# A change to a kernel

A Trainium2 kernel in raw Bass. Each change is traced through the code before it is run; then its result is given, and at the end why.

## The kernel

This version passes the check below. Parts that the changes do not touch are left out, as marked.

~~~python
import concourse.bass as bass
from concourse import mybir
from contextlib import ExitStack
F32 = mybir.dt.float32
BF16 = mybir.dt.bfloat16
F32R = mybir.dt.float32r
I32 = mybir.dt.int32
ALU = mybir.AluOpType
ACT = mybir.ActivationFunctionType
AX = mybir.AxisListType
P = 128
NODES = 6250
D = 256
BK = 112
NB = 56
NP = NB * BK
EDGES = 106250
G = 15
T = NB * G
Q = 14
PB = NB // Q
J = T // Q
CAP = P * J
KB = NB // Q
GN = KB * BK
TR = P + 1
NROW = 1 + Q * TR
E = 8
HEADS = 8
MH = D // HEADS
BIG = 1.0e30
ROUND = 12582912.0
NONE = 4.0e6
CW = 2 * (P + 1)
HALVES = [(0, 8), (8, 15)]
# ... lines 36 to 42 stand in the diff
        self.buffers, self.ahead = buffers, ahead
        self.dim = width // heads
        self.table = width + 8
        self.row = width + 2 * heads
        self.den = width
        self.max = width + heads
        self.act_heads = act_heads
L1 = Layer("l1", 8, 512, 4, 2, 12)
L2 = Layer("l2", 1, 256, 1, 3, 6)
# ... lines 52 to 72 stand in the diff
        return ins
    def done(self):
        self.eng.wait_ge(self.sem, self.base + self.n)
    def block(self, n, per):
        self.base, self.n, self.per = n * per, 0, per
    def end(self):
        assert self.n == self.per, (self.n, self.per)
def broad(ap, n):
    return ap.unsqueeze(len(ap.shape)).to_broadcast([*ap.shape, n])
class Scope:
    def __init__(self, nc, tag):
        self.nc, self.tag, self.stack, self.held = nc, tag, ExitStack(), []
    def __enter__(self):
        self.stack.__enter__()
        return self
    def __exit__(self, *a):
        out = self.stack.__exit__(*a)
        if self.held and a[0] is None:
            self.nc.clear_and_free_semaphores(self.held)
            self.nc.all_engine_barrier()
        return out
    def sb(self, name, shape, dt=F32):
        return self.stack.enter_context(self.nc.sbuf_tensor(f"{self.tag}_{name}", shape, dt))
    def ps(self, name, shape, dt=F32):
        return self.stack.enter_context(self.nc.psum_tensor(f"{self.tag}_{name}", shape, dt))
    def sem(self, name):
        self.held.append(self.nc.alloc_semaphore(f"{self.tag}_{name}"))
        return self.held[-1]
    def sems(self, name, n=2):
        return [self.sem(f"{name}{i}") for i in range(n)]
    def block(self):
# ... lines 104 to 124 stand in the diff
        mv = s.sb("mv", [BK, NB, 2])
        sd = s.sb("sd", [BK, NB])
        rstd = s.sb("rstd", [BK, NB])
        xn = s.sb("xn", [BK, 2, D])
# ... lines 129 to 162 stand in the diff
            sp.wait_ge(blanked, 1)
            starts = a["starts"].rearrange("(p c t) h -> p c (t h)", p=P, c=GB)
# ... lines 165 to 175 stand in the diff
            sp.wait_ge(xt_out[1], 16 * (NB // 2))
        @block.gpsimd
        def _(pool):
# ... lines 179 to 312 stand in the diff
        nc.gpsimd.indirect_dma_start(
            out=starts, out_offset=bass.IndirectOffsetOnAxis(ap=k.index[:, 0, n:n + 1], axis=0),
            in_=k.er[:, n, 0:width], in_offset=None, bounds_check=P * T - 1, oob_is_err=False).then_inc(done, 16)
def index_pass(nc, a, k):
    with Scope(nc, "at") as s:
        ones = s.sb("ones", [P, P])
        below = s.sb("below", [NB, NB])
        four = s.sb("four", [NB, 3, Q])
        cum = s.sb("cum", [NB, BK])
        rsb = s.sb("rsb", [NB, P])
        lead = s.sb("lead", [NB, 1])
        seg = s.sb("seg", [P, 6, Q])
        v = s.sb("v", [P, 6, Q])
        inc = s.sb("inc", [P, 6, Q])
        exc = s.sb("exc", [P, 6, Q])
        c1 = s.sb("c1", [P, Q])
        mk = s.sb("mk", [P, 2, Q, Q])
        red = s.sb("red", [P, 4, Q])
        pos = s.sb("pos", [P, Q])
        tmp = s.sb("tmp", [P, 4, Q])
        over = s.sb("over", [P, Q])
        own_len = s.sb("own_len", [P, Q])
        own_at = s.sb("own_at", [P, Q])
        ali_at = s.sb("ali_at", [P, Q])
# ... lines 337 to 344 left out
        par = s.sb("par", [P, 3, Q], I32)
        piece = s.sb("piece", [Q, 3, Q])
        lone = s.sb("lone", [Q, 2])
        ali_i = s.sb("ali_i", [Q, 1], I32)
        piece_ready, piece_in = s.sem("piece_ready"), s.sem("piece_in")
# ... lines 350 to 361 left out
        took = s.sb("took", [P, 4, Q, J], I32)
        at_i = s.sb("at_i", [P, J], I32)
        at = s.sb("at", [P, J])
# ... lines 365 to 367 left out
        dst = s.sb("dst", [P, Q, J])
        own = s.sb("own", [P, Q])
        open_ = s.sb("open", [P, Q])
        inner = s.sb("inner", [P, 1])
        shift = s.sb("shift", [P, P])
# ... lines 373 to 375 left out
        p_s = s.ps("p_s", [P, 512])
        p_r = s.ps("p_r", [P, 512])
        p_n = s.ps("p_n", [P, 512])
        p_o = [s.ps(f"p_o{i}", [P, 512]) for i in range(4)]
        step, sum_asked, summed = s.sem("step"), s.sem("sum_asked"), s.sem("summed")
        turn_asked, turned, index_ready, scattered = s.sem("turn_asked"), s.sem("turned"), s.sem("index_ready"), s.sem("scattered")
# ... lines 382 to 385 left out
        def take(eng, i, pad, done):
            for q in range(Q):
                first = eng.value_load(par[0:1, i, q:q + 1], min_val=0, max_val=(Q + 1) * CAP)
                for j, edges in enumerate(pad):
                    eng.dma_start(took[:, 2 * j + i, q, :],
                                  edges[bass.ds(first, CAP)].rearrange("(p j) -> p j", p=P)).then_inc(done, 16)
        @block.sync
        def _(sp):
            sp.wait_ge(par_ready, 1)
            take(sp, 0, (k.dst_pad, k.src_pad), taken)
            sp.wait_ge(taken, 16 * 2 * Q)
        @block.gpsimd
        def _(pool):
            nc.gpsimd.iota(at_i[:, :], [[1, J]], base=0, channel_multiplier=J).then_inc(iota_made, 1)
            pool.wait_ge(index_ready, 1)
            scatter_starts(nc, k, pool, a["starts"], 8, None, scattered)
            pool.wait_ge(piece_ready, 1)
            nc.gpsimd.indirect_dma_start(out=k.ali_dst[:, :], out_offset=None, in_=k.dst_pad.unsqueeze(1),
                                         in_offset=bass.IndirectOffsetOnAxis(ap=ali_i[:, 0:1], axis=0)).then_inc(piece_in, 16)
# ... lines 405 to 407 left out
        def _(act):
            act.wait_ge(par_ready, 1)
            take(act, 1, (k.dst_pad, k.src_pad), taken2)
            act.wait_ge(taken2, 16 * 2 * Q)
        @block.vector
        def _(dve):
            c = Steps(dve, step)
# ... lines 415 to 417 left out
            def across(x):
                return x.unsqueeze(1).to_broadcast([P, Q, Q])
            c(V.memset(ones[:, :], 1.0))
            c(V.tensor_scalar(below[:, :], k.iota[0:NB, 0:NB], k.iop[0:NB, 0:1], None, ALU.is_gt))
            c(V.tensor_scalar(four[:, 0, :], k.iota[0:NB, 0:Q], -float(KB), k.iop[0:NB, 0:1], ALU.mult, ALU.add))
            c(V.memset(seg[:, :, :], 1.0))
            c(V.tensor_scalar(iopm[:, :], k.iop[:, :], -1.0, None, ALU.add))
            c.done()
            c(V.memset(seg[:, :, 0:1], 0.0))
            c(V.tensor_scalar(four[:, 1, :], four[:, 0, :], 0.0, None, ALU.is_ge))
            c(V.tensor_scalar(four[:, 2, :], four[:, 0, :], float(KB - 1), None, ALU.is_le))
            c(V.tensor_scalar(shift[:, :], k.iota[:, :], iopm[:, 0:1], None, ALU.is_equal))
            c(V.tensor_scalar(inner[:, :], k.iop[:, :], float(P - 1), None, ALU.is_lt))
            c.done()
            c(V.tensor_tensor(four[:, 1, :], four[:, 1, :], four[:, 2, :], ALU.mult))
            c(V.tensor_tensor_scan(cum[:, :], ones[0:NB, 0:BK], k.hist[:, :], 0.0, ALU.mult, ALU.add))
            c.done()
            V.tensor_copy(rsb[:, :], cum[:, BK - 1:BK].to_broadcast([NB, P])).then_inc(sum_asked, 1)
# ... lines 436 to 438 left out
            c(V.tensor_scalar(c1[:, :], p_s[:, 16:16 + Q], -float(CAP), None, ALU.add))
            c.done()
            c(V.tensor_scalar(cum[:, :], cum[:, :], lead[:, 0:1], None, ALU.add))
            c(V.tensor_scalar(v[:, 2, :], c1[:, :], 0.0, None, ALU.max))
            c(V.tensor_scalar(v[:, 3, :], c1[:, :], 0.0, None, ALU.is_equal))
# ... lines 444 to 447 left out
            c(V.tensor_tensor(edge[:, 0, :], cum[:, :], k.hist[:, :], ALU.subtract))
            c(V.tensor_scalar(edge[:, 1, :], cum[:, :], -1.0, None, ALU.add))
            c.done()
            flat = "p a q -> p (a q)"
            c(V.tensor_tensor_scan(inc[:, :, :].rearrange(flat), seg[:, :, :].rearrange(flat), v[:, :, :].rearrange(flat),
                                   0.0, ALU.mult, ALU.add))
            c.done()
            c(V.tensor_tensor(exc[:, :, :], inc[:, :, :], v[:, :, :], ALU.subtract))
            c.done()
            dn, up, small, big = v[:, 1, :], v[:, 2, :], v[:, 4, :], v[:, 5, :]
            c(V.tensor_tensor(mk[:, 0, :, :], broad(exc[:, 1, :], Q), across(inc[:, 2, :]), ALU.is_lt))
# ... lines 459 to 461 left out
            c(V.tensor_tensor(mk[:, 0, :, :], mk[:, 0, :, :], broad(small, Q), ALU.mult))
# ... lines 463 to 466 left out
            c(V.tensor_reduce(red[:, 0, :], over_last(mk[:, 0, :, :]), AX.X, ALU.add))
            c(V.tensor_reduce(red[:, 1, :], mk[:, 0, :, :], AX.X, ALU.add))
            c(V.tensor_tensor(mk[:, 1, :, :], mk[:, 0, :, :], broad(dn, Q), ALU.mult))
            c.done()
            c(V.tensor_reduce(red[:, 2, :], over_last(mk[:, 1, :, :]), AX.X, ALU.add))
            c(V.tensor_tensor(tmp[:, 0, :], exc[:, 4, :], red[:, 1, :], ALU.subtract))
# ... lines 473 to 479 left out
            c(V.tensor_tensor(over[:, :], red[:, 2, :], inc[:, 2, :], ALU.subtract))
            c(V.tensor_tensor(own_at[:, :], red[:, 2, :], exc[:, 2, :], ALU.subtract))
# ... lines 482 to 520 left out
            V.memset(ones[:, 0:1], 1.0).then_inc(par_ready, 1)
# ... lines 522 to 587 left out
            dve.wait_ge(turned, 1)
# ... lines 589 to 591 left out
            V.memset(ones[:, 0:1], 1.0).then_inc(index_ready, 1)
# ... lines 593 to 605 left out
            V.memset(ones[:, 0:1], 1.0).then_inc(piece_ready, 1)
            dve.wait_ge(piece_ready, 1)
# ... lines 608 to 655 left out
        def _(pe):
# ... lines 657 to 662 left out
            last.then_inc(turned, 1)
            pe.wait_ge(own_ready, 1)
            nc.tensor.matmul(p_n[:, 0:Q], shift[:, :], dst[:, :, 0], start=True, stop=True).then_inc(shifted, 1)
# ... lines 666 to 669 left out
class Mixing:
    HALF = NB // 2
    def __init__(self, nc, a, k, s, tails, stored):
        self.nc, self.a, self.k, self.tails = nc, a, k, tails
        self.wkv = s.sb("wkv", [P, 2, 512])
        self.wq = s.sb("wq", [P, 2, D])
        self.wproj = s.sb("wproj", [P, 2, D])
        self.bproj = s.sb("bproj", [1, D])
        self.one = s.sb("one", [1, BK])
        self.zero = s.sb("zero", [P, CW])
        self.xt = s.sb("xt", [P, 2, 2, BK])
        self.low = s.sb("low", [P, 512])
        self.exps = s.sb("exps", [P, 512])
        self.kphi = s.sb("kphi", [BK, D])
        self.vext = s.sb("vext", [BK, 2, P + 1])
        self.qt = s.sb("qt", [P, 2 * BK])
        self.cbd = s.sb("cbd", [P, 2, P])
        self.ksum = s.sb("ksum", [P, 2, 4])
        self.q = s.sb("q", [P, 2, 2 * BK])
        self.x = s.sb("x", [BK, 2, D])
        self.den = s.sb("den", [BK, 8])
        self.att = s.sb("att", [BK, D])
        self.att_t = s.sb("att_t", [P, 2 * BK])
        self.res = s.sb("res", [BK, 2, D])
        self.p_kv, self.p_q, self.p_c = s.ps("p_kv", [P, 512]), s.ps("p_q", [P, 512]), s.ps("p_c", [P, 512])
        self.loaded, self.zeroed, self.step = s.sem("qkv_loaded"), s.sem("zeroed"), s.sem("ctx_step")
        self.xt_in, self.projected = s.sems("xt_in"), s.sem("projected")
        self.low_ready, self.exp_ready = s.sem("low_ready"), s.sem("exp_ready")
        self.phi_ready, self.q_kept, self.q_out = s.sem("phi_ready"), s.sem("q_kept"), s.sem("q_out")
        self.ctx_added, self.ctx_ready, self.ctx_spread = s.sem("ctx_added"), s.sem("ctx_ready"), s.sem("ctx_spread")
        self.q_in, self.x_in, self.den_step = s.sems("q_in"), s.sems("x_in"), s.sem("den_step")
        self.ad_ready, self.att_ready, self.turned = s.sem("ad_ready"), s.sem("att_ready"), s.sem("att_turned")
        self.att_kept, self.o_ready, self.res_ready = s.sem("att_kept"), s.sem("o_ready"), s.sem("res_ready")
        self.res_out = s.sems("res_out")
# ... lines 704 to 706 left out
    def sync_first(self, sp):
        a = self.a
        sp.dma_start(self.wkv[:, :, :], a["wkv"].rearrange("(k p) n -> p k n", p=P)).then_inc(self.loaded, 16)
        sp.dma_start(self.wq[:, :, :], a["wq"].rearrange("(k p) n -> p k n", p=P)).then_inc(self.loaded, 16)
        sp.dma_start(self.wproj[:, :, :], a["wproj"].rearrange("(k p) n -> p k n", p=P)).then_inc(self.loaded, 16)
        sp.dma_start(self.bproj[:, :], a["bproj"]).then_inc(self.loaded, 16)
        for t in (0, 1):
            self.load_turned(sp, t)
    def load_turned(self, sp, t):
        wait(sp, self.projected, t - 1)
        sp.dma_start(self.xt[:, t % 2, :, :].rearrange("p m v -> p (m v)"),
                     self.k.turned[:, t * 2 * BK:(t + 1) * 2 * BK]).then_inc(self.xt_in[t % 2], 16)
    def load_query(self, sp, t):
# ... lines 720 to 722 left out
        sp.dma_start(self.x[:, t % 2, :], self.a["x"][t * BK:(t + 1) * BK, :]).then_inc(self.x_in[t % 2], 16)
# ... lines 724 to 743 left out
    def vector_first(self, dve):
# ... lines 745 to 747 left out
        nc.vector.memset(self.zero[:, :], 0.0).then_inc(self.zeroed, 1)
# ... lines 749 to 762 left out
    def spread(self, dve):
# ... lines 764 to 768 left out
        for m in range(2):
            at = m * (P + 1)
# ... lines 771 to 775 left out
        nc.vector.memset(self.zero[:, 0:1], 0.0).then_inc(self.ctx_spread, 1)
    def quotient(self, dve, t):
# ... lines 778 to 784 left out
        nc.vector.tensor_tensor(self.att[:, :].rearrange("p (h e) -> p h e", h=HEADS),
                                self.p_kv[0:BK, 0:D].rearrange("p (h e) -> p h e", h=HEADS),
                                broad(self.den[:, :], MH), ALU.mult).then_inc(self.att_ready, 1)
    def residual(self, dve, t):
        nc = self.nc
        dve.wait_ge(self.o_ready, t + 1)
        dve.wait_ge(self.x_in[t % 2], t // 2 * 16 + 16)
# ... lines 792 to 822 left out
    def turn(self, act, t):
        act.wait_ge(self.turned, t + 1)
        wait(act, self.o_ready, t)
        self.nc.scalar.copy(self.att_t[:, :], self.p_q[:, 0:2 * BK]).then_inc(self.att_kept, 1)
# ... lines 827 to 838 left out
    def project(self, pe, t):
        nc = self.nc
        if t == 0:
            pe.wait_ge(self.loaded, 16 * 4)
            pe.wait_ge(self.zeroed, 1)
            nc.tensor.matmul(self.p_c[:, 0:CW], self.zero[:, 0:P], self.zero[:, :], start=True, stop=False,
                             skip_group_check=True)
        pe.wait_ge(self.xt_in[t % 2], t // 2 * 16 + 16)
        wait(pe, self.q_kept, t)
        for kt in range(2):
# ... lines 849 to 854 left out
    def context(self, pe, t):
# ... lines 856 to 861 left out
        if t == NB - 1:
            nc.tensor.matmul(self.p_c[:, 0:CW], self.zero[:, 0:P], self.zero[:, :], start=False, stop=True,
                             skip_group_check=True).then_inc(self.ctx_ready, 1)
# ... lines 865 to 875 left out
    def turn_back(self, pe, t):
# ... lines 877 to 880 left out
        last.then_inc(self.turned, 1)
    def output(self, pe, t):
# ... lines 883 to 888 left out
        nc.tensor.matmul(self.p_c[0:BK, 0:D], self.one[:, :], self.bproj[:, :], start=False, stop=True).then_inc(self.o_ready, 1)
# ... lines 890 to 940 left out
class Tails:
    def __init__(self, nc, a, k, L, s, sums):
        self.nc, self.k, self.L, self.tails = nc, k, L, sums
        H, R, W = L.heads, L.row, L.width
        self.fin = s.sb("fin", [P, R])
        self.chain = s.sb("chain", [H, 2, P])
        self.gm = s.sb("gm", [P, H])
        self.dd = s.sb("dd", [P, 2, H])
        self.ss = s.sb("ss", [P, 2, H])
        self.ts = s.sb("ts", [P, W + H])
        self.tl = s.sb("tl", [P, R])
        self.cr = s.sb("cr", [P, R])
        self.cb = s.sb("cb", [P, R])
        self.sel = s.sb("sel", [P, P])
        self.none = s.sb("none", [1, R])
        self.p_w = s.ps("p_w", [P, 512])
        self.p_x = s.ps("p_x", [P, 512])
        self.step, self.scan_step = s.sem("tail_step"), s.sem("scan_step")
        self.kept, self.turned, self.scanned, self.back = s.sem("fin_kept"), s.sem("max_turned"), s.sem("max_scanned"), s.sem("max_back")
        self.exp_asked, self.exp_done = s.sem("exp_asked"), s.sem("exp_done")
        self.asked, self.summed, self.ready = s.sem("tail_asked"), s.sem("tail_summed"), s.sem("tail_ready")
        self.spread, self.cb_ready = s.sem("carry_spread"), s.sem("cb_ready")
        self.out, self.none_set = s.sem("tail_out"), s.sem("none_set")
        self.at_s, self.at_g, self.at_d, self.at_c = 0, P, P + 8, P + 16
# ... lines 965 to 971 left out
    def scalar_keep(self, act, q, final):
        wait(act, self.ready, q)
        self.nc.scalar.copy(self.fin[:, :], final).then_inc(self.kept, 1)
    def tensor_turn(self, pe, q):
        L = self.L
        pe.wait_ge(self.kept, q + 1)
        self.nc.tensor.transpose(self.p_x[0:L.heads, self.at_s:self.at_s + P], self.fin[:, L.max:L.row], self.k.ident[:, :]
                                 ).then_inc(self.turned, 1)
    def vector_scan(self, dve, q):
        nc, k, H = self.nc, self.k, self.L.heads
        dve.wait_ge(self.turned, q + 1)
# ... lines 983 to 1061 left out
    def vector(self, dve, n, j):
# ... lines 1063 to 1065 left out
        at = n % PB * G + j
# ... lines 1067 to 1074 left out
    def scalar(self, act, n, j):
# ... lines 1076 to 1078 left out
        at = n % PB * G + j
# ... lines 1080 to 1095 left out
def edge_pass(nc, a, k, L, work_of):
# ... lines 1097 to 1100 left out
    with Scope(nc, "e" + L.name[1]) as s:
        er = s.sb("er", [P, T, EW])
# ... lines 1103 to 1118 left out
        er_in, er0_in, step, er_ready = s.sem("er_in"), s.sem("er0_in"), s.sem("step"), s.sem("er_ready")
        head_step = s.sem("head_step")
        rows_in = s.sems("rows_in", B)
        d_ready, wr_ready = s.sem("d_ready"), s.sem("wr_ready")
        scaled, summed = s.sem("scaled"), s.sem("summed")
        dm_ready, den_ready = s.sems("dm_ready"), s.sem("den_ready")
        stored = s.sems("stored")
# ... lines 1126 to 1130 left out
        def _(sp):
            sp.wait_ge(ali_out, 16)
            sp.dma_start(er[:, :, :].rearrange("p (q j) h -> p q (j h)", q=Q), starts.rearrange("(q p j) h -> p q (j h)", p=P, q=Q)).then_inc(er_in, 16)
# ... lines 1134 to 1136 left out
            for n in range(NB):
                work.sync_start(sp, n)
                for i, (c0, c1) in enumerate(HALVES):
# ... lines 1140 to 1142 left out
                    sp.wait_ge(summed, n * G + c1)
                    sp.wait_ge(dm_ready[i], n + 1)
                    sp.dma_start(out[n // PB, :, n % PB * G + c0:n % PB * G + c1, :], ring[:, i, 0:c1 - c0, :]).then_inc(stored[i], 16)
# ... lines 1146 to 1150 left out
        def _(pool):
            nc.gpsimd.indirect_dma_start(out=er_ali[:, :], out_offset=None, in_=er_table,
                                         in_offset=bass.IndirectOffsetOnAxis(ap=k.ali_dst[:, 0:1], axis=0)).then_inc(ali_in, 16)
            pool.wait_ge(ali_in, 16)
            nc.gpsimd.indirect_dma_start(
                out=starts, out_offset=bass.IndirectOffsetOnAxis(ap=k.ali_row[:, 0:1], axis=0),
                in_=er_ali[:, 0:EW], in_offset=None, bounds_check=P * T - 1, oob_is_err=False).then_inc(ali_out, 16)
            for q in range(Q):
                nc.gpsimd.indirect_dma_start(out=er0[:, q, :], out_offset=None, in_=er_table,
                                             in_offset=bass.IndirectOffsetOnAxis(ap=k.dst0[:, q:q + 1], axis=0)
                                             ).then_inc(er0_in, 16)
            for n in range(NB):
                for g in range(G):
                    wait(pool, summed, (n - B) * G + g + 1)
                    nc.gpsimd.indirect_dma_start(out=rows[:, n % B, g, :], out_offset=None, in_=table,
                                                 in_offset=bass.IndirectOffsetOnAxis(ap=k.src[:, n * G + g:n * G + g + 1], axis=0)
# ... lines 1167 to 1170 left out
        def _(dve):
# ... lines 1172 to 1190 left out
            flat = "p h j -> p (h j)"
            by_head = "p (h e) -> p h e"
            ch = Steps(dve, head_step)
            def head(n):
                b = n % 2
                dve.wait_ge(rows_in[n % B], (n // B + 1) * 16 * G)
# ... lines 1197 to 1214 left out
                nc.vector.tensor_tensor(d[:, :, 1:G1], eext[:, :, 1:G1], mext[:, b, :, 1:G1], ALU.subtract).then_inc(d_ready, 1)
            head(0)
            for n in range(NB):
# ... lines 1218 to 1223 left out
                wait(dve, summed, n * G)
# ... lines 1225 to 1232 left out
                dve.wait_ge(scaled, n * G + 1)
                nc.vector.tensor_tensor(ring[:, 0, 0, 0:W], ring[:, 0, 0, 0:W], rows[:, rb, 0, 0:W], ALU.add).then_inc(summed, 1)
                c.done()
                nc.vector.tensor_tensor_scan(dext[:, b, :, :].rearrange(flat), kext[:, :, :].rearrange(flat),
                                             wr[:, b, :, :].rearrange(flat), 0.0, ALU.mult, ALU.add).then_inc(den_ready, 1)
                for i, (c0, c1) in enumerate(HALVES):
                    if i == 1:
                        wait(dve, stored[1], n * 16)
                    for j in range(max(c0, 1), c1):
# ... lines 1242 to 1248 left out
                        dve.wait_ge(scaled, n * G + (j + 1))
                        dve.wait_ge(summed, n * G + j)
# ... lines 1251 to 1254 left out
        def _(act):
            work.scalar_first(act)
            act.wait_ge(er_ready, 1)
            for n in range(NB):
                b, rb = n % 2, n % B
                act.wait_ge(d_ready, n + 1)
                wait(act, summed, (n - 1) * G)
# ... lines 1262 to 1265 left out
                for i, (c0, c1) in enumerate(HALVES):
                    for j in range(c0, c1):
                        for h in range(AH):
                            at = slice(h * dim, (h + 1) * dim)
# ... lines 1270 to 1279 left out
                if n % PB == PB - 1:
                    act.wait_ge(summed, (n + 1) * G)
# ... lines 1282 to 1287 left out
def hidden_pass(nc, a, k):
    L = L1
    with Scope(nc, "hi") as s:
        w2 = s.sb("w2", [P, 4, D + 16])
        alr = s.sb("alr", [P, 2, D])
        prod = s.sb("prod", [P, 4, D])
# ... lines 1294 to 1305 left out
        frow = s.sb("frow", [BK, 2, L2.table])
        p_t = [s.ps(f"p_t{i}", [P, 512]) for i in range(2)]
        p_f = [s.ps(f"p_f{i}", [P, 512]) for i in range(2)]
        loaded, step, wlr_ready = s.sem("loaded"), s.sem("step"), s.sem("wlr_ready")
        rows_in, d_ready, sc_ready = s.sems("rows_in", 2 * KB), s.sem("d_ready"), s.sem("sc_ready")
        agg_ready, neg_ready, ex_ready = s.sem("agg_ready"), s.sem("neg_ready"), s.sem("ex_ready")
        hid_ready, t_ready, ht_ready, f_ready = s.sem("hid_ready"), s.sem("t_ready"), s.sem("ht_ready"), s.sem("f_ready")
        er_kept, row_copied, row_out, er_out = s.sem("er_kept"), s.sem("row_copied"), s.sems("row_out"), s.sem("er_out")
# ... lines 1314 to 1316 left out
        def _(sp):
            sp.dma_start(w2[:, :, 0:D], a["w2"].rearrange("(k p) n -> p k n", p=P)).then_inc(loaded, 16)
            sp.dma_start(alr[:, 0, :], a["al2"].to_broadcast([P, D])).then_inc(loaded, 16)
            sp.dma_start(alr[:, 1, :], a["ar2"].to_broadcast([P, D])).then_inc(loaded, 16)
        @block.gpsimd
        def _(pool):
            def scatter(n):
                pool.wait_ge(er_kept, n + 1)
                nc.gpsimd.indirect_dma_start(
                    out=k.starts2, out_offset=bass.IndirectOffsetOnAxis(ap=k.index[:, 0, n:n + 1], axis=0),
                    in_=k.er[:, n, 0:1], in_offset=None, bounds_check=P * T - 1, oob_is_err=False).then_inc(scattered, 16)
            for n in range(NB):
                b = n % (2 * KB)
                wait(pool, agg_ready, n - 2 * KB + 1)
                for i, (at, src) in enumerate([(1, a["sums1"]), (2, k.tails1)]):
                    nc.gpsimd.indirect_dma_start(out=rows[:, b, i, :], out_offset=None, in_=src,
                                                 in_offset=bass.IndirectOffsetOnAxis(ap=k.index[:, at, n:n + 1], axis=0)
# ... lines 1334 to 1340 left out
        def _(dve):
# ... lines 1342 to 1344 left out
            dve.wait_ge(loaded, 48)
# ... lines 1346 to 1350 left out
            nc.vector.memset(prod[:, 0, 0:1], 0.0).then_inc(wlr_ready, 1)
            def shares(g):
                gb = g % 2
                c1.block(g, 6)
                at = rows[:, gb * KB:(gb + 1) * KB, :, :]
# ... lines 1356 to 1381 left out
            for n in range(NB):
                g, i, b = n // KB, n % KB, n % 2
                at = rows[:, n % (2 * KB), :, :]
# ... lines 1385 to 1399 left out
        def _(act):
# ... lines 1401 to 1404 left out
            def turned(n, b):
                act.wait_ge(t_ready, n + 1)
                wait(act, f_ready, n - 1)
                nc.scalar.copy(ht[:, b, :, :].rearrange("p k v -> p (k v)"), p_t[b][:, 0:4 * BK]).then_inc(ht_ready, 1)
# ... lines 1409 to 1458 left out
class Experts:
    LAST = (Q + 2) * PB
    def __init__(self, nc, a, k, s, tails, stored):
# ... lines 1462 to 1473 left out
        self.shift = s.sb("shift", [P, 2, E * 2])
# ... lines 1475 to 1481 left out
        self.stats = s.sb("stats", [BK, KB, 6])
        self.mv = s.sb("mv", [BK, KB, 2])
        self.var = s.sb("var", [BK, KB])
        self.sd = s.sb("sd", [BK, KB])
        self.rstd = s.sb("rstd", [BK, KB])
        self.xt = s.sb("xt", [P, 2, GN])
# ... lines 1488 to 1501 left out
        self.step, self.gate_step, self.first_step = s.sem("join_step"), s.sem("gate_step"), s.sem("first_step")
# ... lines 1503 to 1507 left out
        self.xn_ready, self.t_ready, self.xt_ready = s.sem("xn_ready"), s.sem("t_ready"), s.sem("xt_ready")
# ... lines 1509 to 1515 left out
    def at(self, f, e, mt):
# ... lines 1517 to 1562 left out
    def gather(self, pool, g, i, j):
# ... lines 1564 to 1571 left out
        src = self.k.tails2[0:1 + (g + 1) * TR, :] if j else self.a["sums2"][0:(g + 1) * CAP, :]
        nc.gpsimd.indirect_dma_start(out=self.rows[:, i, j, :], out_offset=None, in_=src,
                                     in_offset=bass.IndirectOffsetOnAxis(
# ... lines 1575 to 1584 left out
    def vector_first(self, dve):
        nc, k, bn, scale, shift = self.nc, self.k, self.bn, self.scale, self.shift
        c = Steps(dve, self.first_step)
        nc.vector.memset(self.bo[:, :, :], 0.0).then_inc(self.bo_set, 1)
        for q in range(Q):
            first = dve.value_load(k.block[0:1, 0, q:q + 1], min_val=0, max_val=NB - KB)
# ... lines 1591 to 1679 left out
    def norm(self, dve, g):
        nc = self.nc
        c = self.join_steps(dve, g, 22)
        dve.wait_ge(self.sd_done, g + 1)
        c(nc.vector.reciprocal(self.rstd[:, :], self.sd[:, :]))
        c.done()
        for i in range(KB):
            nc.vector.tensor_scalar(self.rows[:, i, 0, 0:D], self.y[:, g % 3, i, :], self.mv[:, i, 0:1], self.rstd[:, i:i + 1],
                                    ALU.subtract, ALU.mult).then_inc(self.xn_ready, 1)
# ... lines 1689 to 1763 left out
    def turned(self, act, g, bank):
        act.wait_ge(self.t_ready, 2 * g + bank + 1)
        wait(act, self.gate_ready, g)
        wait(act, self.a_filled, self.at(g, 0, 0))
        for i in range(2):
            at = (2 * bank + i) * BK
            last = self.nc.scalar.copy(self.xt[:, :, at:at + BK],
                                       self.p_u[bank][:, i * 2 * BK:(i + 1) * 2 * BK].rearrange("p (m v) -> p m v", m=2))
        last.then_inc(self.xt_ready, 1)
# ... lines 1773 to 1834 left out
        for bank in range(2):
# ... lines 1836 to 1842 left out
    def turn(self, pe, g):
# ... lines 1844 to 1846 left out
        for i in range(KB):
# ... lines 1848 to 1850 left out
            for mt in range(2):
                at = (i % 2 * 2 + mt) * BK
# ... lines 1853 to 1868 left out
        for bank in range(2):
# ... lines 1870 to 1921 left out
        k.turned = scratch("turned", (P, NB * 2 * BK))
        k.queries = scratch("queries", (P, NB * 2 * BK))
        k.dst_pad = scratch("dst_pad", ((Q + 2) * CAP,), I32)
        k.src_pad = scratch("src_pad", ((Q + 2) * CAP,), I32)
# ... lines 1926 to 1928 left out
        k.iota = k.sb("iota", [P, P])
        k.iop = k.sb("iop", [P, 1])
        k.ident = k.sb("ident", [P, P])
# ... lines 1932 to 1934 left out
        k.src = k.sb("src", [P, T], I32)
# ... lines 1936 to 1943 left out
            k.er = nodes.sb("er", [BK, NB, 8])
            k.hist = nodes.sb("hist", [NB, BK])
# ... lines 1946 to 1990 left out
~~~

## The check

Each version is built for the chip and then run in the instruction-level simulator with its race detector on. The run must end, and the outputs must be finite and agree with the reference within bounds. A version can fail by a data race, a semaphore race, a deadlock, NaN or inf, wrong values, a read of memory that it has not written, or a refusal by the build. The simulator fills memory that was never written with NaN and refuses most reads of bytes that still belong to an earlier tile.

## Change 1, to the kernel above

~~~diff
--- before.py
+++ after.py
@@ -36,7 +36,9 @@
 LENGTH = [c1 - c0 for c0, c1 in HALVES]
 GB = 7
 XB = NB // GB
-assert P * T == Q * CAP >= EDGES and NP >= NODES and NB % GB == 0 and NB % 2 == 0
+SW = 320
+SL = P * T // SW // BK
+assert P * T == Q * CAP >= EDGES and NP >= NODES and NB % GB == 0 and NB % 2 == 0 and SL * SW * BK == P * T
 class Layer:
     def __init__(self, name, heads, width, act_heads, buffers, ahead):
         self.name, self.heads, self.width = name, heads, width
@@ -52,21 +54,9 @@
 def wait(eng, sem, value):
     if not isinstance(value, int) or value > 0:
         eng.wait_ge(sem, value)
-def sweep(eng, body):
-    body(0, 0, 0)
-    body(1, 1, 0)
-    with eng.Fori(1, NB // 2 - 1, 1) as t:
-        body(t * 2, 0, t)
-        body(t * 2 + 1, 1, t)
-    body(NB - 2, 0, NB // 2 - 1)
-    body(NB - 1, 1, NB // 2 - 1)
-def wait_apart(eng, own, sem, value, passed):
-    eng.wait_ge(sem, value)
-    own.sem_inc(passed)
 class Steps:
-    def __init__(self, eng, sem, passed=None):
+    def __init__(self, eng, sem):
         self.eng, self.sem, self.base, self.n = eng, sem, 0, 0
-        self.passed = passed
     def __call__(self, ins):
         ins.then_inc(self.sem, 1)
         self.n += 1
@@ -104,21 +94,26 @@
         return self.stack.enter_context(self.nc.Block())
 def node_pass(nc, a, k):
     with Scope(nc, "na") as s:
-        w1 = s.sb("w1", [P, 2, 512])
+        w1 = s.sb("w1", [P, 2, 2, D + 8])
         alr = s.sb("alr", [P, 2, 512])
-        prod = s.sb("prod", [P, 512])
-        wlr = s.sb("wlr", [P, 2, 16])
+        prod = s.sb("prod", [P, 2, D])
         io_i = s.sb("io_i", [P, P], I32)
         iop_i = s.sb("iop_i", [P, 1], I32)
-        io_b = s.sb("io_b", [P, P], BF16)
-        zero = s.sb("zero", [P, P])
-        dst = s.sb("dst", [P, T], I32)
-        dstf = s.sb("dstf", [P, T])
-        hif = s.sb("hif", [P, T])
-        hi = s.sb("hi", [P, T], BF16)
-        lo = s.sb("lo", [P, T], BF16)
-        oneh = s.sb("oneh", [P, 2, G, NB], BF16)
-        onel = s.sb("onel", [P, 2, G, BK], BF16)
+        first_i = s.sb("first_i", [BK, SL, 2], I32)
+        first = s.sb("first", [BK, SL])
+        thr = s.sb("thr", [BK, SL, NB])
+        own = s.sb("own", [BK, NB])
+        ones = s.sb("ones", [BK, 1], BF16)
+        mask = s.sb("mask", [BK, 2, SL, BK], BF16)
+        piece = s.sb("piece", [BK, NB], I32)
+        found = s.sb("found", [BK, 4, SW], I32)
+        under = s.sb("under", [BK, SW], BF16)
+        within = s.sb("within", [BK, NB])
+        cum = s.sb("cum", [BK, NB])
+        cum1 = s.sb("cum1", [BK, NB])
+        iop1 = s.sb("iop1", [BK, 1])
+        shift = s.sb("shift", [BK, BK])
+        corner = s.sb("corner", [BK, BK])
         x = s.sb("x", [BK, NB, D])
         blank = s.sb("blank", [P, T // GB * 8])
         stats = s.sb("stats", [BK, NB, 6])
@@ -129,34 +124,37 @@
         xt = s.sb("xt", [P, 2, 2, BK])
         frow = s.sb("frow", [BK, 2, L1.table])
         p_t = [s.ps(f"p_t{i}", [P, 512]) for i in range(2)]
-        p_f = [s.ps(f"p_f{i}", [P, 512]) for i in range(2)]
-        p_lr = [s.ps(f"p_lr{i}", [P, 512]) for i in range(2)]
-        p_acc = s.ps("p_acc", [P, 512])
-        p_h = p_acc[0:NB, 0:BK]
-        loaded, dst_in, pad_out = s.sem("loaded"), s.sem("dst_in"), s.sem("pad_out")
+        p_f = [[s.ps(f"p_f{i}{h}", [P, 512]) for h in range(2)] for i in range(2)]
+        p_c = s.ps("p_c", [P, 512])
+        p_h = s.ps("p_h", [P, 512])
+        loaded, first_in, pad_out = s.sem("loaded"), s.sem("first_in"), s.sem("pad_out")
         iota_made, step = s.sem("iota_made"), s.sem("step")
         const_ready, wlr_ready = s.sem("const_ready"), s.sem("wlr_ready")
         x_in = s.sems("x_in", GB)
-        passed, mv_ready, rstd_ready = s.sem("passed"), s.sem("mv_ready"), s.sem("rstd_ready")
+        mv_ready, rstd_ready = s.sem("mv_ready"), s.sem("rstd_ready")
         xn_ready, t_ready, xt_ready = s.sem("xn_ready"), s.sem("t_ready"), s.sem("xt_ready")
         f_ready = s.sem("f_ready")
         row_copied, row_out, xt_out = s.sem("row_copied"), s.sems("row_out"), s.sems("xt_out")
-        onehot_ready, counted = s.sem("onehot_ready"), s.sem("counted")
-        lr_copied, acc_ready, er_out = s.sem("lr_copied"), s.sem("acc_ready"), s.sem("er_out")
-        blanked, blank_out, passed_sp = s.sem("blanked"), s.sem("blank_out"), s.sem("passed_sp")
+        mask_ready, counted, piece_ready = s.sem("mask_ready"), s.sem("counted"), s.sem("piece_ready")
+        found_in, within_ready = s.sems("found_in", 4), s.sem("within_ready")
+        cum_ready, hist_ready, er_out = s.sem("cum_ready"), s.sem("hist_ready"), s.sem("er_out")
+        blanked, blank_out = s.sem("blanked"), s.sem("blank_out")
         block = s.block()
+        flat_dst = a["dst"].rearrange("p t -> (p t)")
         @block.sync
         def _(sp):
-            sp.dma_start(dst[:, :], a["dst"]).then_inc(dst_in, 16)
+            sp.dma_start(first_i[:, :, :], flat_dst.rearrange("(i p w) -> p i w", i=SL, p=BK)[:, :, 0:2]).then_inc(first_in, 16)
             for i in range(GB):
                 n = i * XB
                 sp.dma_start(x[:, n:n + XB, :], a["x"][n * BK:(n + XB) * BK, :].rearrange("(n p) d -> p n d", p=BK)
                              ).then_inc(x_in[i], 16)
                 if i == 0:
-                    sp.dma_start(w1[:, :, :], a["w1"].rearrange("(k p) n -> p k n", p=P)).then_inc(loaded, 16)
+                    w1_in = a["w1"].rearrange("(k p) (h n) -> p k h n", p=P, h=2)
+                    for kt in range(2):
+                        sp.dma_start(w1[:, kt, :, 0:D], w1_in[:, kt, :, :]).then_inc(loaded, 16)
                     sp.dma_start(alr[:, 0, :], a["al1"].to_broadcast([P, 512])).then_inc(loaded, 16)
                     sp.dma_start(alr[:, 1, :], a["ar1"].to_broadcast([P, 512])).then_inc(loaded, 16)
-            for pad, flat in ((k.dst_pad, a["dst"].rearrange("p t -> (p t)")), (k.src_pad, a["src"].rearrange("p t -> (p t)"))):
+            for pad, flat in ((k.dst_pad, flat_dst), (k.src_pad, a["src"].rearrange("p t -> (p t)"))):
                 sp.dma_start(pad[CAP:CAP + Q * CAP], flat).then_inc(pad_out, 16)
                 sp.dma_start(pad[0:CAP], flat[0:CAP]).then_inc(pad_out, 16)
                 sp.dma_start(pad[CAP + Q * CAP:2 * CAP + Q * CAP], flat[0:CAP]).then_inc(pad_out, 16)
@@ -165,11 +163,10 @@
             for i in range(GB):
                 sp.dma_start(starts[:, i, :], blank[:, :]).then_inc(blank_out, 16)
             sp.dma_start(k.starts2.rearrange("(p t) h -> p (t h)", p=P), blank[:, 0:T]).then_inc(blank_out, 16)
-            def keep_turned(n, b, use):
-                wait_apart(sp, nc.sync, xt_ready, n + 1, passed_sp)
-                sp.dma_start(k.turned[:, bass.ds(n * 2 * BK, 2 * BK)], xt[:, b, :, :].rearrange("p m v -> p (m v)")
-                             ).then_inc(xt_out[b], 16)
-            sweep(sp, keep_turned)
+            for n in range(NB):
+                sp.wait_ge(xt_ready, n + 1)
+                sp.dma_start(k.turned[:, n * 2 * BK:(n + 1) * 2 * BK], xt[:, n % 2, :, :].rearrange("p m v -> p (m v)")
+                             ).then_inc(xt_out[n % 2], 16)
             sp.wait_ge(pad_out, 16 * 6)
             sp.wait_ge(blank_out, 16 * (GB + 1))
             sp.wait_ge(xt_out[0], 16 * (NB // 2))
@@ -179,134 +176,182 @@
             nc.gpsimd.iota(io_i[:, :], [[1, P]], base=0, channel_multiplier=0).then_inc(iota_made, 1)
             nc.gpsimd.iota(iop_i[:, :], [[0, 1]], base=0, channel_multiplier=1).then_inc(iota_made, 1)
             nc.gpsimd.memset(blank[:, :], 0.0).then_inc(blanked, 1)
+            pieces = flat_dst.rearrange("(c w) -> c w", w=SW)
+            for n in range(NB):
+                pool.wait_ge(piece_ready, n + 1)
+                wait(pool, within_ready, n - 3)
+                nc.gpsimd.indirect_dma_start(out=found[:, n % 4, :], out_offset=None, in_=pieces,
+                                             in_offset=bass.IndirectOffsetOnAxis(ap=piece[:, n:n + 1], axis=0)
+                                             ).then_inc(found_in[n % 4], 16)
         @block.vector
         def _(dve):
-            c = Steps(dve, step, passed)
+            V = nc.vector
+            c = Steps(dve, step)
             dve.wait_ge(iota_made, 2)
-            c(nc.vector.tensor_copy(k.iota[:, :], io_i[:, :]))
-            c(nc.vector.tensor_copy(io_b[:, :], io_i[:, :]))
-            c(nc.vector.tensor_copy(k.iop[:, :], iop_i[:, :]))
-            c(nc.vector.memset(zero[:, :], 0.0))
-            c.done()
-            nc.vector.tensor_scalar(k.ident[:, :], k.iota[:, :], k.iop[:, 0:1], None, ALU.is_equal).then_inc(const_ready, 1)
-            dve.wait_ge(dst_in, 16)
-            c(nc.vector.tensor_copy(dstf[:, :], dst[:, :]))
-            c.done()
-            c(nc.vector.tensor_scalar(hif[:, :], dstf[:, :], 0.5, 1.0 / BK, ALU.add, ALU.mult))
-            c.done()
-            c(nc.vector.tensor_scalar(hif[:, :], hif[:, :], -0.5, ROUND, ALU.add, ALU.add))
-            c.done()
-            c(nc.vector.tensor_scalar(hif[:, :], hif[:, :], -ROUND, None, ALU.add))
-            c.done()
-            c(nc.vector.tensor_copy(hi[:, :], hif[:, :]))
-            c(nc.vector.scalar_tensor_tensor(lo[:, :], hif[:, :], -float(BK), dstf[:, :], ALU.mult, ALU.add))
-            c.done()
+            c(V.tensor_copy(k.iota[:, :], io_i[:, :]))
+            c(V.tensor_copy(k.iop[:, :], iop_i[:, :]))
+            c(V.memset(ones[:, :], 1.0))
+            c(V.memset(corner[:, :], 0.0))
+            c.done()
+            V.tensor_scalar(k.ident[:, :], k.iota[:, :], k.iop[:, 0:1], None, ALU.is_equal).then_inc(const_ready, 1)
+            c(V.tensor_scalar(own[:, :], k.iota[0:BK, 0:NB], float(BK), k.iop[0:BK, 0:1], ALU.mult, ALU.add))
+            c(V.tensor_scalar(iop1[:, :], k.iop[0:BK, :], 1.0, None, ALU.add))
+            c(V.tensor_scalar(corner[:, 0:1], k.iop[0:BK, :], float(BK - 1), None, ALU.is_equal))
+            dve.wait_ge(first_in, 16)
+            c(V.tensor_copy(first[:, :], first_i[:, :, 0]))
+            c.done()
+            c(V.tensor_scalar(shift[:, :], k.iota[0:BK, 0:BK], iop1[:, 0:1], None, ALU.is_equal))
+            for i in range(SL):
+                c(V.tensor_scalar(thr[:, i, :], k.iota[0:BK, 0:NB], -float(BK), first[:, i:i + 1], ALU.mult, ALU.add))
+            c.done()
+            def deviations(i):
+                c.done()
+                for n in range(i * XB, (i + 1) * XB):
+                    c(V.bn_aggr(mv[:, n, :], stats[:, n, :]))
+                c.done()
+                at = slice(i * XB, (i + 1) * XB)
+                V.tensor_scalar(rstd[:, at], mv[:, at, 1], 1e-5, None, ALU.add).then_inc(mv_ready, 1)
+            def inverses(i):
+                at = slice(i * XB, (i + 1) * XB)
+                dve.wait_ge(rstd_ready, i + 1)
+                c(V.reciprocal(rstd[:, at], sd[:, at]))
+                c.done()
+            def norm(n):
+                wait(dve, t_ready, n - 1)
+                V.tensor_scalar(xn[:, n % 2, :], x[:, n, :], mv[:, n, 0:1], rstd[:, n:n + 1], ALU.subtract, ALU.mult
+                                ).then_inc(xn_ready, 1)
+            def reached(n):
+                wait(dve, counted, n - 1)
+                V.tensor_tensor(mask[:, n % 2, :, :], k.iota[0:BK, 0:BK].unsqueeze(1).to_broadcast([BK, SL, BK]),
+                                broad(thr[:, :, n], BK), ALU.is_ge).then_inc(mask_ready, 1)
+            def chosen(n):
+                dve.wait_ge(counted, n + 1)
+                V.tensor_scalar(piece[:, n:n + 1], p_c[0:BK, n:n + 1], -1.0, 0.0, ALU.add, ALU.max).then_inc(piece_ready, 1)
+            def inside(n):
+                dve.wait_ge(found_in[n % 4], n // 4 * 16 + 16)
+                wait(dve, within_ready, n)
+                c(V.tensor_tensor(under[:, :], found[:, n % 4, :], own[:, n:n + 1].to_broadcast([BK, SW]), ALU.is_le))
+                c.done()
+                V.tensor_reduce(within[:, n:n + 1], under[:, :], AX.X, ALU.add).then_inc(within_ready, 1)
+            dve.wait_ge(x_in[0], 16)
+            for n in range(XB):
+                c(V.bn_stats(stats[:, n, :], x[:, n, :]))
+            deviations(0)
+            dve.wait_ge(loaded, 4 * 16)
+            for kt in range(2):
+                for lr in range(2):
+                    c(V.tensor_tensor(prod[:, :, :], w1[:, kt, :, 0:D],
+                                      alr[:, lr, :].rearrange("p (h n) -> p h n", h=2), ALU.mult))
+                    c.done()
+                    c(V.tensor_reduce(w1[:, kt, lr, D:D + 8], prod[:, :, :].rearrange("p g (h d) -> p (g h) d", h=4),
+                                      AX.X, ALU.add))
+                    c.done()
+            V.memset(prod[:, 0, 0:1], 0.0).then_inc(wlr_ready, 1)
+            inverses(0)
+            norm(0)
             for n in range(NB):
-                if n % XB == 0:
-                    dve.wait_ge(x_in[n // XB], 16)
-                c(nc.vector.bn_stats(stats[:, n, :], x[:, n, :]))
-                if n == XB - 1:
-                    dve.wait_ge(loaded, 3 * 16)
-                    for kt in range(2):
-                        for lr in range(2):
-                            c(nc.vector.tensor_tensor(prod[:, :], w1[:, kt, :], alr[:, lr, :], ALU.mult))
-                            c.done()
-                            c(nc.vector.tensor_reduce(wlr[:, kt, 8 * lr:8 * lr + 8],
-                                                      prod[:, :].rearrange("p (h d) -> p h d", h=8), AX.X, ALU.add))
-                            c.done()
-                    nc.vector.memset(prod[:, 0:1], 0.0).then_inc(wlr_ready, 1)
-            c.done()
-            nc.vector.sem_inc(passed)
-            for n in range(NB):
-                c(nc.vector.bn_aggr(mv[:, n, :], stats[:, n, :]))
-            c.done()
-            nc.vector.tensor_scalar(rstd[:, :], mv[:, :, 1], 1e-5, None, ALU.add).then_inc(mv_ready, 1)
-            dve.wait_ge(rstd_ready, 1)
-            c(nc.vector.reciprocal(rstd[:, :], sd[:, :]))
-            c.done()
-            def norm(n, b):
-                wait(dve, t_ready, n - 1)
-                nc.vector.tensor_scalar(xn[:, b, :], x[:, bass.ds(n, 1), :].rearrange("p a d -> p (a d)"),
-                                        mv[:, bass.ds(n, 1), 0:1].rearrange("p a d -> p (a d)"),
-                                        rstd[:, bass.ds(n, 1)], ALU.subtract, ALU.mult).then_inc(xn_ready, 1)
-            norm(0, 0)
-            def vec(n, b, use):
-                if not (isinstance(n, int) and n == NB - 1):
-                    norm(n + 1, 1 - b)
-                wait(dve, counted, n - 1)
-                nc.vector.tensor_tensor(oneh[:, b, :, :], broad(hi[:, bass.ds(n * G, G)], NB),
-                                        io_b[:, 0:NB].unsqueeze(1).to_broadcast([P, G, NB]), ALU.is_equal)
-                nc.vector.tensor_tensor(onel[:, b, :, :], broad(lo[:, bass.ds(n * G, G)], BK),
-                                        io_b[:, 0:BK].unsqueeze(1).to_broadcast([P, G, BK]),
-                                        ALU.is_equal).then_inc(onehot_ready, 1)
-                dve.wait_ge(f_ready, n + 1)
-                wait(dve, row_out[b], use * 16)
-                nc.vector.tensor_copy(frow[:, b, 512:520], p_lr[b][0:BK, 0:8])
-                nc.vector.tensor_copy(k.er[:, bass.ds(n, 1), :].rearrange("p a h -> p (a h)"),
-                                      p_lr[b][0:BK, 8:16]).then_inc(lr_copied, 1)
-            sweep(dve, vec)
-            dve.wait_ge(acc_ready, 1)
-            nc.vector.tensor_copy(k.hist[:, :], p_h)
+                i, m = n // XB, n % XB
+                if n < NB - 1:
+                    norm(n + 1)
+                reached(n)
+                if i < GB - 1:
+                    if m == 0:
+                        dve.wait_ge(x_in[i + 1], 16)
+                    if m < XB // 2:
+                        for v in (n + XB + m, n + XB + m + 1):
+                            c(V.bn_stats(stats[:, v, :], x[:, v, :]))
+                    if m == XB // 2:
+                        deviations(i + 1)
+                    if m == XB - 2:
+                        inverses(i + 1)
+                if n >= 1:
+                    chosen(n - 1)
+                if n >= 4:
+                    inside(n - 4)
+            chosen(NB - 1)
+            for n in range(NB - 4, NB):
+                inside(n)
+            dve.wait_ge(within_ready, NB)
+            c(V.tensor_scalar(cum[:, :], p_c[0:BK, 0:NB], -1.0, 0.0, ALU.add, ALU.max))
+            c(V.memset(cum1[:, 0:1], 0.0))
+            c.done()
+            c(V.scalar_tensor_tensor(cum[:, :], cum[:, :], float(SW), within[:, :], ALU.mult, ALU.add))
+            c.done()
+            V.tensor_copy(cum1[:, 1:NB], cum[:, 0:NB - 1]).then_inc(cum_ready, 1)
+            dve.wait_ge(hist_ready, 1)
+            c(V.tensor_copy(k.hist[:, :], p_h[0:NB, 0:BK]))
+            c.done()
+            c(V.tensor_tensor(k.hist[:, :], k.hist[:, :], p_h[0:NB, P:P + BK], ALU.subtract))
+            c.done()
         @block.scalar
         def _(act):
-            act.wait_ge(mv_ready, 1)
-            nc.scalar.activation(sd[:, :], rstd[:, :], ACT.Sqrt).then_inc(rstd_ready, 1)
-            def turned(n, b, use):
+            def deviation(i):
+                at = slice(i * XB, (i + 1) * XB)
+                act.wait_ge(mv_ready, i + 1)
+                nc.scalar.activation(sd[:, at], rstd[:, at], ACT.Sqrt).then_inc(rstd_ready, 1)
+            def turned(n):
+                b = n % 2
                 act.wait_ge(t_ready, n + 1)
                 wait(act, f_ready, n - 1)
-                wait(act, xt_out[b], use * 16)
+                wait(act, xt_out[b], n // 2 * 16)
                 nc.scalar.copy(xt[:, b, :, :], p_t[b][:, 0:2 * BK].rearrange("p (m v) -> p m v", m=2)).then_inc(xt_ready, 1)
-            turned(0, 0, 0)
-            def sca(n, b, use):
-                if not (isinstance(n, int) and n == NB - 1):
-                    turned(n + 1, 1 - b, use + b)
+            deviation(0)
+            turned(0)
+            for n in range(NB):
+                b = n % 2
+                if n < NB - 1:
+                    turned(n + 1)
                 act.wait_ge(f_ready, n + 1)
-                wait(act, row_out[b], use * 16)
-                nc.scalar.copy(frow[:, b, 0:512], p_f[b][0:BK, :]).then_inc(row_copied, 1)
+                wait(act, row_out[b], n // 2 * 16)
+                nc.scalar.copy(frow[:, b, 0:D], p_f[b][0][0:BK, 0:D])
+                nc.scalar.copy(frow[:, b, D:2 * D], p_f[b][1][0:BK, 0:D])
+                nc.scalar.copy(frow[:, b, 512:520], p_f[b][0][0:BK, D:D + 8])
+                nc.scalar.copy(k.er[:, n, :], p_f[b][1][0:BK, D:D + 8]).then_inc(row_copied, 1)
                 act.wait_ge(row_copied, n + 1)
-                act.wait_ge(lr_copied, n + 1)
-                act.dma_start(a["table1"][bass.ds(n * BK, BK), :], frow[:, b, :]).then_inc(row_out[b], 16)
-            sweep(act, sca)
+                act.dma_start(a["table1"][n * BK:(n + 1) * BK, :], frow[:, b, :]).then_inc(row_out[b], 16)
+                if n % XB == XB // 2 and n // XB < GB - 1:
+                    deviation(n // XB + 1)
             act.dma_start(a["er1"].rearrange("(n p) h -> p n h", p=BK), k.er[:, :, :]).then_inc(er_out, 16)
             act.wait_ge(er_out, 16)
             act.wait_ge(row_out[0], 16 * (NB // 2))
             act.wait_ge(row_out[1], 16 * (NB // 2))
         @block.tensor
         def _(pe):
-            def transposes(n, b):
+            def transposes(n):
+                b = n % 2
                 pe.wait_ge(xn_ready, n + 1)
                 wait(pe, xt_ready, n - 1)
                 for m in range(2):
                     last = nc.tensor.transpose(p_t[b][:, m * BK:(m + 1) * BK], xn[:, b, m * P:(m + 1) * P], k.ident[0:BK, 0:BK])
                 last.then_inc(t_ready, 1)
-            def products(n, b):
+            def products(n):
+                b = n % 2
                 pe.wait_ge(xt_ready, n + 1)
                 wait(pe, row_copied, n - 1)
-                wait(pe, lr_copied, n - 1)
                 for kt in range(2):
-                    nc.tensor.matmul(p_f[b][0:BK, :], xt[:, b, kt, :], w1[:, kt, :], start=kt == 0, stop=kt == 1)
-                for kt in range(2):
-                    last = nc.tensor.matmul(p_lr[b][0:BK, 0:16], xt[:, b, kt, :], wlr[:, kt, :], start=kt == 0, stop=kt == 1)
+                    for h in range(2):
+                        last = nc.tensor.matmul(p_f[b][h][0:BK, 0:D + 8], xt[:, b, kt, :], w1[:, kt, h, :],
+                                                start=kt == 0, stop=kt == 1)
                 last.then_inc(f_ready, 1)
-            def count(n, b):
-                pe.wait_ge(onehot_ready, n + 1)
-                for g in range(G):
-                    last = nc.tensor.matmul(p_h, oneh[:, b, g, :], onel[:, b, g, :],
-                                            start=False, stop=False, skip_group_check=True)
+            def count(n):
+                pe.wait_ge(mask_ready, n + 1)
+                for i in range(SL):
+                    last = nc.tensor.matmul(p_c[0:BK, n:n + 1], mask[:, n % 2, i, :], ones[:, :],
+                                            start=i == 0, stop=i == SL - 1)
                 last.then_inc(counted, 1)
             pe.wait_ge(const_ready, 1)
             pe.wait_ge(wlr_ready, 1)
-            pe.wait_ge(loaded, 3 * 16)
-            nc.tensor.matmul(p_h, zero[:, 0:NB], zero[:, 0:BK], start=True, stop=False, skip_group_check=True)
-            transposes(0, 0)
-            def mat(n, b, use):
-                if not (isinstance(n, int) and n == NB - 1):
-                    transposes(n + 1, 1 - b)
-                products(n, b)
-                count(n, b)
-            sweep(pe, mat)
-            nc.tensor.matmul(p_h, zero[:, 0:NB], zero[:, 0:BK], start=False, stop=True,
-                             skip_group_check=True).then_inc(acc_ready, 1)
+            pe.wait_ge(loaded, 4 * 16)
+            transposes(0)
+            for n in range(NB):
+                if n < NB - 1:
+                    transposes(n + 1)
+                products(n)
+                count(n)
+            pe.wait_ge(cum_ready, 1)
+            nc.tensor.matmul(p_h[0:NB, 0:BK], cum[:, :], k.ident[0:BK, 0:BK], start=True, stop=True)
+            nc.tensor.matmul(p_h[0:NB, P:P + BK], cum[:, :], shift[:, :], start=True, stop=False)
+            nc.tensor.matmul(p_h[0:NB, P:P + BK], cum1[:, :], corner[:, :], start=False, stop=True).then_inc(hist_ready, 1)
 def scatter_starts(nc, k, pool, starts, width, ready, done):
     for n in range(NB):
         wait(pool, ready, n + 1 if ready else 0)
~~~

### Trace

1. The diff in order.
   - Constants: SW=320, SL=107520/320/112=3, plus an assert.
   - `sweep`, `wait_apart` and `Steps.passed` are removed.
   - SBUF: `w1` becomes [P,2,2,264]. One-hot buffers give way to `first`, `thr`, `own`, `mask`, `piece`, `found`, `under`, `within`, `cum`, `cum1`, `shift`, `corner`.
   - PSUM: `p_f` takes four banks, and `p_c` and `p_h` one each.
   - Semaphores: `mask_ready`, `counted`, `piece_ready`, `found_in` x4, `within_ready`, `cum_ready`, `hist_ready`.
   - sync: loads `first_i`, splits the w1 load, unrolls the xt store. gpsimd: 56 piece gathers.
   - vector: grouped statistics, masks, piece choice, counts, histogram. scalar: grouped Sqrt, four copies per tile. tensor: merged products, three count matmuls per tile, three closing matmuls.

2. Constants and space. 3·320·112 = 107520 = P·T, so the assert holds. PSUM: 2 `p_t` + 4 `p_f` + `p_c` + `p_h` = 8 banks, exactly all of them. In SBUF, `oneh` (3360 B), `onel` (6720 B) and the T-wide buffers leave, while `found` adds 5120 B, `mask` 1344 B and the rest is small, so the scope shrinks.

3. w1 loading. The load is two DMAs, one per kt, plus two for `alr`, so `loaded` reaches 64. DVE and PE both wait `4 * 16`. Columns D:D+8 are not loaded; the reduce into `w1[:, kt, lr, D:D + 8]` writes them for both kt and both lr. `"p g (h d) -> p (g h) d"` gives 8 groups of 64, matching eight outputs. The PE waits `wlr_ready`, whose memset follows `c.done()`. Every byte the products read has a writer first.

4. Does the arithmetic give the histogram? `thr` = first − 112n, and the mask is j ≥ thr, that is first ≤ 112n+j. The three matmuls contract 112 partitions each and sum over 336 pieces, so `p_c[j,n]` counts pieces starting at or below the node. If the edges are sorted, piece = count−1, `found` holds that piece, and piece·320+within is the cumulative count. Sortedness is set outside the printed lines. `cum` through `ident` transposes it; `shift` supplies cum[j−1]; `corner` and `cum1` supply the previous tile's last value at j=0. The subtraction is the histogram. The second `start=True` in `p_h` clears bits, not the finished columns 0:112. Each final DVE operation takes one PSUM input.

5. Statistics groups, XB=8. For m=0..3, v = 8(i+1)+2m and the next, covering all eight tiles. m=4 runs `deviations(i+1)`, m=6 `inverses(i+1)`, and m=7 first uses the new group in `norm(n + 1)`. Can the Sqrt handshake hang? At n=6 DVE waits `rstd_ready` 2. ACT posts it after its tile 4, which needs `f_ready` 5, hence products(4) and xn 5 and 6, all issued by DVE no later than its iteration 5. `norm(7)` needs `t_ready` 6, posted in PE iteration 4. The chain moves forward; no cycle appears.

6. Output slots. Four ACT copies per tile, with `row_copied` on the last. ACT is a strict FIFO by the Trainium skill's TensorE page, and `act.wait_ge(row_copied, n + 1)` stands before the row DMA. `products` waits `row_copied` n−1, so p_f[b] of tile n−2 is drained. `frow` reuse waits `row_out[b]` at n//2·16: n=2 waits 16, n=55 waits 432. `xt` reuse waits `f_ready` n−1 and `xt_out[b]`. These close.

7. Gather ring. Gather n=4 overwrites slot 0 after `within_ready` 1, which is inside(0). DVE's inside(4) waits `found_in[0]` 32. At n=55, slot 3, the wait is 13·16+16=224. `under` is reused only after `within_ready` n. The next DMA on one `found_in` cannot start before the earlier one was consumed, so no partial increments mix. `piece` columns are distinct.

8. Mask ring. `reached(n)` waits `counted` n−1, so count(n−2) has released the slot. Good for the mask bytes.

9. The `p_c` bank. Is DVE's read ordered against the PE's next write? `chosen(n)` executes `dve.wait_ge(counted, n + 1)` and reads `p_c[0:BK, n:n + 1]`. That orders count(n) before it. The next writer is count(n+1), whose only own wait is `pe.wait_ge(mask_ready, n + 2)`. DVE iteration n+1 issues `norm(n + 2)`, then `reached(n + 1)`, and only later `chosen(n)`. So `mask_ready` n+2 is posted before the read.

   First trip: DVE iteration 1 posts mask 1, then does two bn_stats and `chosen(0)`, reading column 0. The PE in iteration 1 does transposes(2), products(1), count(1), writing column 1. Products(1) waits `xt_ready` 2 and no row copies; nothing waits `piece_ready` on the PE.

   Middle trip, n+1=29 (m=5): DVE does norm(30), reached(29), then at once `chosen(28)` on column 28, while count(29) is released by that same mask.

   Last trip: iteration 55 does `reached(55)` then `chosen(54)`, against count(55).

10. Could another wait order them indirectly? transposes(n+2) needs `xn_ready` n+3, posted before the mask. products(n+1) needs `xt_ready` n+2 and `row_copied` n, which depend on ACT and earlier PE work. `chosen(n)` posts only `piece_ready`, consumed by the pool, whose gather reaches DVE as inside(n) three iterations later. No path leads from the read to count(n+1), and none the other way, since the read waits only `counted` n+1.

11. Does disjointness of columns save it? Both cover partitions 0:112 of one 2 KiB bank. The Trainium skill's PSUM page says a TensorE write and a VectorE read on one bank × quadrant collide even at disjoint columns, with an error and mostly wrong data for the reader. The hardware does not stall. The bytes are disjoint, so a detector looking only at bytes would see nothing; one looking at banks sees 55 unordered pairs.

12. Remaining operand checks. GpSimd touches no PSUM; `within` is an fp32 reduction of bf16 flags; 0/1 are exact in bf16. `corner`'s second write follows `c.done()`, as does `shift`'s read of `iop1`.

13. Weighing. Arithmetic, slots, counts and progress close. The one open place is `p_c`: nothing orders `chosen(n)` against count(n+1) in the same bank. Forecast: the check reports a PSUM bank conflict between the DVE read and the PE write, unless it judges by bytes or the timings happen never to meet.

Verdict before the run: it fails with a data race (chance of passing: 33 in 100).

### Result

The version failed with a data race.

~~~text
PsumBankConflict: PSUM bank conflict (core 0): DVE READ(na_p_c) and the earlier PE WRITE(na_p_c) both use PSUM bank 6, partitions 0-31, and nothing orders them: the earlier instruction is PE instruction #20 and engine DVE is only synchronized with PE instructions through #11.
Prior Instruction I-2016 :  PE Matmult out=[dt.float32@na_p_c_set+1:[[512, 112], [1, 1]]] in=[dt.bfloat16@na_ones_set:[[1, 112], [1, 1]], dt.bfloat16@na_mask_set+560:[[672, 112], [1, 112]]] start_tensor_calc=False stop_tensor_calc=True tile_size=(128, 128) tile_position=(0, 0)  update:S[na_counted]++1
Current Instruction I-549 : DVE TensorScalarPtr wait:S[na_counted]>=1 out=[dt.int32@na_piece_set:[[56, 112], [1, 1]]] in=[dt.float32@na_p_c_set:[[512, 112], [1, 1]], -1, 0] op0=AluOpType.add reverse0=False op1=AluOpType.max reverse1=False apply_transpose=False is_tensor_scalar_addr=False is_scalar_tensor_tensor=False is_tensor_tensor_scan=False negate_second_output=False  update:S[na_piece_ready]++1
~~~

## Trying a fix

Step 9 found it. The DVE read waiting `na_counted` >= 1 is `chosen(0)`; the PE Matmult at `p_c` column 1 (#20, past #11) is the last of `count(1)`, released by `reached(1)`. All eight banks are taken, so `count(n)` must wait for `chosen(n - 1)`, through `piece_ready`.

~~~diff
--- before.py
+++ after.py
@@ -336,4 +336,5 @@
             def count(n):
                 pe.wait_ge(mask_ready, n + 1)
+                wait(pe, piece_ready, n)
                 for i in range(SL):
                     last = nc.tensor.matmul(p_c[0:BK, n:n + 1], mask[:, n % 2, i, :], ones[:, :],
~~~

Each `chosen(n)` now lies between `count(n)` and `count(n + 1)`, and the final read of `p_c` follows the last count. The new wait closes no cycle: `chosen(n - 1)` needs only `counted` n, and what DVE awaits before it in iteration n comes from earlier PE and ACT trips. The pool's wait on `piece_ready` stays sound, since only DVE increments it. What remains is a value or operand fault that the early stop hid. Chance of passing: 87 in 100.

The patched version passed the check.

The run confirms that `wait(pe, piece_ready, n)` cures the fault without closing a cycle, though not on a chip. It gives up the overlap of `chosen(n - 1)` with count(n). "must wait" is too strong: `p_h` is idle until `cum_ready`, so counts could alternate with its bank, if each read took its column from the bank that holds it and all were read before `cum_ready`. "comes from earlier PE and ACT trips" is incomplete: at `m == 0` DVE also awaits `x_in`.

## Why change 1 failed

The rule, stated by the message and by the Trainium skill's PSUM page, is that two engines may not use one bank and quadrant at once, even at disjoint columns. A chip would be harmed when the accesses overlap: the page reports a collision error and mostly wrong read data. Before the change `p_acc` was read only after `acc_ready`.

The trace in hindsight. The forecast was right. Step 9 decided it by comparing the posting of `mask_ready` with the later `chosen(n)`; step 10 ruled out an indirect order. The 55 pairs recount correctly (n = 0 to 54). Step 11's doubt is settled: the detector judges by bank and quadrant, not bytes. Step 4's sorted edges rest on inputs not printed; the patched version's pass agrees with its arithmetic.

To carry over. When per-tile results move to separate columns of one PSUM bank, check that each evacuating read is ordered against every matmul that writes the same quadrants of that bank, the next tile's first; disjoint columns do not separate two engines, while another bank or another quadrant does.
